# A change to a kernel

A Trainium2 kernel in raw Bass. Each change is traced through the code before it is run; then its result is given, and at the end why.

## The inputs

The reference program's inputs, by name, type and shape:

~~~text
x: float32 [512, 768]
src: int32 [8704]
dst: int32 [8704]
edge_type_3: int32 [8704]
edge_type_4: int32 [8704]
L0_gnn_W1: float32 [768, 6144]
L0_gnn_a_src1: float32 [8, 768]
L0_gnn_a_dst1: float32 [8, 768]
L0_gnn_b1: float32 [6144]
L0_gnn_W2: float32 [6144, 768]
L0_gnn_a_src2: float32 [1, 768]
L0_gnn_a_dst2: float32 [1, 768]
L0_gnn_b2: float32 [768]
L1_gnn_W1: float32 [3, 768, 768]
L1_gnn_q1: float32 [768, 4]
L1_gnn_k1: float32 [768, 4]
L1_gnn_b1: float32 [768]
L1_gnn_W2: float32 [3, 768, 768]
L1_gnn_q2: float32 [768, 1]
L1_gnn_k2: float32 [768, 1]
L1_gnn_b2: float32 [768]
L2_gnn_W1: float32 [4, 768, 768]
L2_gnn_root1: float32 [768, 768]
L2_gnn_b1: float32 [768]
L2_gnn_W2: float32 [4, 768, 768]
L2_gnn_root2: float32 [768, 768]
L2_gnn_b2: float32 [768]
L2_gnn_W3: float32 [4, 768, 768]
L2_gnn_root3: float32 [768, 768]
L2_gnn_b3: float32 [768]
L3_gnn_W1: float32 [768, 768]
L3_gnn_b1: float32 [768]
L3_gnn_W2: float32 [768, 768]
L3_gnn_b2: float32 [768]
~~~

## The kernel

This version passes the check below. Parts that the changes do not touch are left out, as marked.

~~~python
from contextlib import ExitStack
import concourse.bass as bass
import numpy as np
from concourse import mybir
F32 = mybir.dt.float32
F32R = mybir.dt.float32r
BF16 = mybir.dt.bfloat16
F16 = mybir.dt.float16
I16 = mybir.dt.int16
I32 = mybir.dt.int32
ALU = mybir.AluOpType
ACT = mybir.ActivationFunctionType
P = 128
N = 512
D = 768
E = 8704
NB = N // P
KB = D // P
HW = D // 2
HEADS0 = 8
HEADS1 = 4
REL3 = 3
REL4 = 4
CH = E // P
NEG = -1.0e30
EPS_SOFTMAX = 1e-16
EPS_NORM = 1e-5
SLOPE = 0.2
GROUPS = [(0, 24), (24, 46), (46, CH)]
PACK = 2.0 ** -12
SHIFT = -0.375
ROUND = 1.5 * 2.0 ** 23
PAIRS = [(1, 0, 1, 0, 1), (1, 2, 3, 2, 3), (0, 0, 1, 4, 5)]
SLOT3 = 4
TOTAL = 7
BIG = 4096.0
def count_edges(nc, edges, counts, masks, flag):
    with ExitStack() as ctx:
        def sb(name, shape, dt):
            return ctx.enter_context(nc.sbuf_tensor(name, shape, dt))
        def sem(name):
            return ctx.enter_context(nc.semaphore(name))
        edge_i = sb("edge_i", [P, 4, CH], I32)
        edge_f = sb("edge_f", [P, 4, CH], F32)
        first = sb("first", [P, CH], F32)
        weight = sb("weight", [P, len(PAIRS), CH], F32)
        node_i = sb("node_i", [P, N], I32)
        node_f = sb("node_f", [P, N], F16)
        src_hot = sb("src_hot", [P, 2, N], BF16)
        dst_hot = sb("dst_hot", [P, 2, N], BF16)
        packed = sb("packed", [P, NB, N], F32)
        whole = sb("whole", [P, NB, N], F32)
        sum_a = sb("sum_a", [P, NB, N], F32)
        sum_b = sb("sum_b", [P, NB, N], F32)
        total = sb("total", [P, NB, N], F32)
        rel_a = sb("rel_a", [P, NB, N], F32)
        rel_b = sb("rel_b", [P, NB, N], F32)
        rel_c = sb("rel_c", [P, NB, N], F32)
        out16 = sb("out16", [P, 2, NB, N], I16)
        mask = sb("mask", [P, 4, NB, N], BF16)
        most = sb("most", [P, 1], F32)
        most_row = sb("most_row", [1, 1], F32)
        flag_i = sb("flag_i", [1, 1], I32)
        ident = sb("ident_c", [P, P], F32)
        ps = ctx.enter_context(nc.psum_tensor("count_ps", [P, 2, NB, N], F32))
        edges_in = sem("edges_in")
        setup = sem("setup")
        iota_done = sem("iota_done")
        ident_done = sem("ident_done")
        hot_ready = sem("hot_ready")
        hot_used = sem("hot_used")
        tile_read = sem("tile_read")
        unpack = sem("unpack")
        unpacked = sem("unpacked")
        out16_ready = sem("out16_ready")
        stored = sem("stored")
        all_done = sem("all_done")
        turned = sem("turned")
        mask_read = sem("mask_read")
        most_ready = sem("most_ready")
        flag_ready = sem("flag_ready")
        chunk_end = []
        for pair in range(len(PAIRS)):
            for lo, hi in GROUPS:
                chunk_end.append(CH * pair + hi)
        block = ctx.enter_context(nc.Block())
        @block.sync
        def _(sp):
            sp.dma_start(edge_i[:], edges).then_inc(edges_in, 16)
            done = 0
            for pair, (_, _, _, slot_a, slot_b) in enumerate(PAIRS):
                for half, slot in enumerate((slot_a, slot_b)):
                    done += 1
                    sp.wait_ge(out16_ready, done)
                    sp.dma_start(counts[slot], out16[:, half]).then_inc(stored, 16)
            for half, slot in enumerate((SLOT3 + 2, TOTAL)):
                done += 1
                sp.wait_ge(out16_ready, done)
                sp.dma_start(counts[slot], out16[:, half]).then_inc(stored, 16)
            for r in range(4):
                sp.wait_ge(mask_read, NB * (r + 1))
                sp.dma_start(masks[r], mask[:, r]).then_inc(stored, 16)
            sp.wait_ge(flag_ready, 1)
            sp.dma_start(flag, flag_i[:]).then_inc(stored, 16)
            sp.wait_ge(stored, 16 * (done + 5))
        @block.gpsimd
        def _(pool):
            nc.gpsimd.iota(node_i[:], pattern=[[1, N]], base=0, channel_multiplier=0).then_inc(iota_done, 1)
            nc.gpsimd.memset(ident[:], 0.0).then_inc(unpack, 1)
            pool.wait_ge(unpack, 1)
            nc.gpsimd.affine_select(out=ident[:], in_=ident[:], compare_op=ALU.not_equal, fill=1.0, base=0,
                                    pattern=[[-1, P]], channel_multiplier=1).then_inc(ident_done, 1)
            steps = [1]
            def step(ins):
                steps[0] += 1
                ins.then_inc(unpack, 1)
                pool.wait_ge(unpack, steps[0])
            group = 0
            for pair in range(len(PAIRS)):
                for g in range(len(GROUPS)):
                    group += 1
                    pool.wait_ge(tile_read, NB * group)
                    step(nc.gpsimd.tensor_scalar(whole[:], packed[:], ROUND, -ROUND, ALU.add, ALU.add))
                    if g == 0:
                        step(nc.gpsimd.tensor_tensor(sum_a[:], packed[:], whole[:], ALU.subtract))
                        nc.gpsimd.tensor_copy(sum_b[:], whole[:]).then_inc(unpacked, 1)
                        pool.wait_ge(unpacked, group)
                    else:
                        step(nc.gpsimd.tensor_tensor(packed[:], packed[:], whole[:], ALU.subtract))
                        step(nc.gpsimd.tensor_tensor(sum_b[:], sum_b[:], whole[:], ALU.add))
                        nc.gpsimd.tensor_tensor(sum_a[:], sum_a[:], packed[:], ALU.add).then_inc(unpacked, 1)
                        pool.wait_ge(unpacked, group)
                keep_a, keep_b = (rel_a, rel_b) if pair == 2 else (sum_a, sum_b)
                step(nc.gpsimd.tensor_scalar(keep_a[:], sum_a[:], -SHIFT * len(GROUPS), 1.0 / PACK, ALU.add, ALU.mult))
                if pair == 2:
                    step(nc.gpsimd.tensor_copy(rel_b[:], sum_b[:]))
                if pair:
                    pool.wait_ge(stored, 32 * pair)
                nc.gpsimd.tensor_copy(out16[:, 0], keep_a[:]).then_inc(out16_ready, 1)
                nc.gpsimd.tensor_copy(out16[:, 1], keep_b[:]).then_inc(out16_ready, 1)
                if pair == 0:
                    step(nc.gpsimd.tensor_tensor(total[:], sum_a[:], sum_b[:], ALU.add))
                elif pair == 1:
                    step(nc.gpsimd.tensor_tensor(total[:], total[:], sum_a[:], ALU.add))
                    step(nc.gpsimd.tensor_tensor(total[:], total[:], sum_b[:], ALU.add))
            step(nc.gpsimd.tensor_tensor(rel_c[:], total[:], rel_a[:], ALU.subtract))
            step(nc.gpsimd.tensor_tensor(rel_c[:], rel_c[:], rel_b[:], ALU.subtract))
            pool.wait_ge(stored, 32 * len(PAIRS))
            nc.gpsimd.tensor_copy(out16[:, 0], rel_c[:]).then_inc(out16_ready, 1)
            nc.gpsimd.tensor_copy(out16[:, 1], total[:]).then_inc(out16_ready, 1)
        @block.scalar
        def _(act):
            for group, end in enumerate(chunk_end):
                act.wait_ge(hot_used, end)
                if group:
                    act.wait_ge(unpacked, group)
                for m in range(NB):
                    nc.scalar.activation(packed[:, m], ps[:, group % 2, m], ACT.Copy, bias=SHIFT).then_inc(tile_read, 1)
        @block.vector
        def _(dve):
            n = [0]
            def step(ins):
                n[0] += 1
                ins.then_inc(setup, 1)
                dve.wait_ge(setup, n[0])
            dve.wait_ge(iota_done, 1)
            nc.vector.tensor_copy(node_f[:], node_i[:]).then_inc(setup, 1)
            n[0] += 1
            dve.wait_ge(edges_in, 16)
            step(nc.vector.tensor_copy(edge_f[:], edge_i[:]))
            for pair, (kinds, type_a, type_b, _, _) in enumerate(PAIRS):
                kind = edge_f[:, 2 + kinds, :]
                step(nc.vector.tensor_scalar(first[:], kind, float(type_a), PACK, ALU.is_equal, ALU.mult))
                step(nc.vector.scalar_tensor_tensor(weight[:, pair, :], kind, float(type_b), first[:],
                                                    ALU.is_equal, ALU.add))
            def one_hot(chunk, pair, c, half):
                nc.vector.tensor_scalar(src_hot[:, half], node_f[:], edge_f[:, 0, bass.ds(c, 1)], None, ALU.is_equal)
                nc.vector.tensor_scalar(dst_hot[:, half], node_f[:], edge_f[:, 1, bass.ds(c, 1)],
                                        weight[:, pair, bass.ds(c, 1)], ALU.is_equal, ALU.mult).then_inc(hot_ready, 1)
            for pair in range(len(PAIRS)):
                for g, (lo, hi) in enumerate(GROUPS):
                    start = lo
                    if pair == 0 and g == 0:
                        one_hot(0, pair, 0, 0)
                        one_hot(1, pair, 1, 1)
                        start = 2
                    with dve.Fori(0, (hi - start) // 2) as i:
                        c = i * 2 + start
                        for half in range(2):
                            dve.wait_ge(hot_used, c + (CH * pair + half - 1))
                            one_hot(c, pair, c + half, half)
            dve.wait_ge(out16_ready, 8)
            nc.vector.tensor_reduce(most[:], total[:], mybir.AxisListType.XY, ALU.max).then_inc(most_ready, 1)
            for t in range(4 * NB):
                dve.wait_ge(turned, t + 1)
                nc.vector.tensor_scalar(mask[:, t // NB, t % NB], ps[:, 0, t % NB], 0.0, NEG,
                                        ALU.is_equal, ALU.mult).then_inc(mask_read, 1)
            dve.wait_ge(turned, 4 * NB + 1)
            step(nc.vector.tensor_reduce(most_row[:], ps[0:1, 1, 0, 0:P], mybir.AxisListType.X, ALU.max))
            nc.vector.tensor_scalar(flag_i[:], most_row[:], BIG, None, ALU.is_ge).then_inc(flag_ready, 1)
        @block.tensor
        def _(pe):
            group = 0
            for pair in range(len(PAIRS)):
                for lo, hi in GROUPS:
                    bank = group % 2
                    if group >= 2:
                        pe.wait_ge(tile_read, NB * (group - 1))
                    def chunk(number, half, first, last):
                        pe.wait_ge(hot_ready, number + 1)
                        for m in range(NB):
                            mm = nc.tensor.matmul(ps[:, bank, m], src_hot[:, half, m * P:(m + 1) * P],
                                                  dst_hot[:, half], start=first, stop=last, skip_group_check=True)
                        mm.then_inc(hot_used, 1)
                    base = CH * pair
                    chunk(base + lo, 0, True, False)
                    chunk(base + lo + 1, 1, False, False)
                    with pe.Fori(0, (hi - lo - 4) // 2) as i:
                        c = i * 2 + (lo + 2)
                        chunk(c + base, 0, False, False)
                        chunk(c + (base + 1), 1, False, False)
                    chunk(base + hi - 2, 0, False, False)
                    chunk(base + hi - 1, 1, False, True)
                    group += 1
            pe.wait_ge(out16_ready, 8)
            pe.wait_ge(ident_done, 1)
            pe.wait_ge(tile_read, NB * group)
            for t, table in enumerate((total, rel_a, rel_b, rel_c)):
                for m in range(NB):
                    if t:
                        pe.wait_ge(mask_read, NB * (t - 1) + m + 1)
                    for s in range(NB):
                        mm = nc.tensor.transpose(ps[:, 0, m, s * P:(s + 1) * P], table[:, s, m * P:(m + 1) * P], ident[:])
                    mm.then_inc(turned, 1)
            pe.wait_ge(most_ready, 1)
            nc.tensor.transpose(ps[0:1, 1, 0, 0:P], most[:], ident[:]).then_inc(turned, 1)
WEIGHT_BLOCKS = 2 * HEADS0 + 2 * REL3 + 3 * (REL4 + 1) + 2
NORM_AT = (1, 2, 5, 7)
B_ROW_AT = (1, 2, 5, 7)
SD_AT = (1, 2, 3, 5)
HEAD_STEPS = 39
PIECES = [(0, slice(0, P)), (1, slice(0, 64)), (1, slice(64, P)), (2, slice(0, P)),
          (3, slice(0, P)), (4, slice(0, 64)), (4, slice(64, P)), (5, slice(0, P))]
def graph_layers(nc, x, weights, attn0, attn1, attn2, bias_cols, bias_rows, counts, masks, flag, kept, out):
    PASSES = 2 * WEIGHT_BLOCKS
    with ExitStack() as ctx:
        def sb(name, shape, dt):
            return ctx.enter_context(nc.sbuf_tensor(name, shape, dt))
        def sem(name):
            return ctx.enter_context(nc.semaphore(name))
# ... lines 251 to 257 left out
        mask = sb("edge_mask", [P, NB, N], BF16)
# ... lines 259 to 264 left out
        ident = sb("ident", [P, P], F32)
# ... lines 266 to 297 left out
        ps = ctx.enter_context(nc.psum_tensor("ps", [P, 8, N], F32))
# ... lines 299 to 341 left out
        step = sem("step")
# ... lines 343 to 350 left out
        @block.sync
        def _(sp):
            for p in range(3):
                sp.dma_start(w_raw[:, p], weights[0, p]).then_inc(raw_in[p], 16)
            with sp.Fori(1, PASSES) as j:
                for p in range(3):
                    sp.wait_ge(w_low, j * 3 + (p - 2))
                    sp.dma_start(w_raw[:, p], weights[bass.ds(j, 1), p]).then_inc(raw_in[p], 16)
        @block.gpsimd
        def _(pool):
            nc.gpsimd.memset(ident[:], 0.0).then_inc(consts, 1)
            nc.gpsimd.memset(ones_f, 1.0).then_inc(consts, 1)
            pool.wait_ge(consts, 2)
            nc.gpsimd.affine_select(out=ident[:], in_=ident[:], compare_op=ALU.not_equal, fill=1.0, base=0,
                                    pattern=[[-1, P]], channel_multiplier=1).then_inc(consts, 1)
            with pool.Fori(0, PASSES // 2) as i:
                for slot in range(2):
                    for p in range(3):
                        pool.wait_ge(w_high, i * 6 + (3 * slot + p + 1))
                        nc.gpsimd.tensor_tensor(w_pair[:, slot, 1, 2 * p:2 * p + 2, :], w_raw[:, p],
                                                w_pair[:, slot, 0, 2 * p:2 * p + 2, :].bitcast(F32),
                                                ALU.subtract).then_inc(w_low, 1)
        @block.tensor
        def _(pe):
            def product(j, m, left, free, value):
                pe.wait_ge(free, value)
                for k in range(KB):
                    if m == 0 and k % 2 == 0:
                        pe.wait_ge(w_low, j * 3 + (k // 2 + 1))
                    for a, b in ((0, 0), (0, 1), (1, 0)):
                        mm = nc.tensor.matmul(ps[:, m, 0:HW], left[:, a, k, m * P:(m + 1) * P], w_pair[:, slot_of[0], b, k, :],
                                              start=(k == 0 and a + b == 0), stop=(k == KB - 1 and a == 1))
                mm.then_inc(prod_done, 1)
            slot_of = [0]
            def turn_small(table, width):
                for m in range(NB):
                    mm = nc.tensor.transpose(ps[0:width, 6, m * P:(m + 1) * P], table[:, m, :], ident[:])
                mm.then_inc(misc_done, 1)
            def spread_source():
                nc.tensor.matmul(ps[:, 7, :], ones[0:2, :], q_rows[0:2, :], start=True, stop=True).then_inc(misc_done, 1)
            def spread_uv():
                nc.tensor.matmul(ps[:, 7, :], pick[:, 0, :], q_rows[:], start=True, stop=True)
                nc.tensor.matmul(ps[:, 6, :], pick[:, 1, :], q_rows[:], start=True, stop=True).then_inc(misc_done, 1)
            def turn(count):
                for f in range(KB):
                    if f >= 2:
                        pe.wait_ge(turn_lo, count + f - 1)
                    for m in range(NB):
                        mm = nc.tensor.transpose(ps[:, 4 + f % 2, m * P:(m + 1) * P], acc[:, m, f * P:(f + 1) * P], ident[:])
                    mm.then_inc(turn_done, 1)
            pe.wait_ge(consts, 5)
            pe.wait_ge(small_in, 32)
# ... lines 403 to 405 left out
            def head(h, parity, j_rows, j_out, with_next, with_last):
# ... lines 407 to 446 left out
                for s in range(NB):
                    for a in range(2):
                        mm = nc.tensor.matmul(ps[:, 6, :], ones[:], prob[:, a, s, :], start=(s + a == 0), stop=(s + a == NB))
                mm.then_inc(misc_done, 1)
                pe.wait_ge(rows_ready, h * 8 + 8)
                for f in range(KB):
                    if with_last or f >= 2:
                        pe.wait_ge(agg_read, h * 6 + (f - 1))
                    for s in range(NB):
                        for a, b in ((0, 0), (0, 1), (1, 0)):
                            mm = nc.tensor.matmul(ps[:, 4 + f % 2, :], rows[parity][:, a, s, f * P:(f + 1) * P], prob[:, b, s, :],
                                                  start=(s + a + b == 0), stop=(s == NB - 1 and a == 1))
                    mm.then_inc(agg_done, 1)
            def out_product(x_head, j, before):
                pe.wait_ge(x_lo, x_head * 10 + 10)
# ... lines 462 to 490 left out
            def row_sums(source, weights_of, first_sem, first_value, units):
                for m in range(NB):
                    for s in range(NB):
                        for a in range(2):
                            mm = nc.tensor.matmul(ps[:, 5, 2 * m:2 * m + 2], weights_of[:, a, s, m * P:(m + 1) * P], ones[:, 0:2],
                                                  start=(s + a == 0), stop=(s + a == NB))
                mm.then_inc(misc_done, 1)
                for u in range(8):
                    n, m = u // 4, u % 4
# ... lines 500 to 503 left out
                    for s in range(NB):
                        for a, b in ((0, 0), (0, 1), (1, 0)):
                            mm = nc.tensor.matmul(ps[:, m, 0:HW], weights_of[:, a, s, m * P:(m + 1) * P],
                                                  source[:, b, s, n * HW:(n + 1) * HW],
                                                  start=(s + a + b == 0), stop=(s == NB - 1 and a == 1))
                    mm.then_inc(row_done, 1)
            pe.wait_ge(x_lo, 84)
            pe.wait_ge(rows_split, NB)
# ... lines 512 to 514 left out
            def max_round(kc_count, q_count, part):
                if part == 0:
                    pe.wait_ge(kc_ready, kc_count)
                    turn_small(kc, 2)
                else:
                    pe.wait_ge(q_ready, q_count)
                    spread_source()
# ... lines 522 to 541 left out
            for g in range(REL3 * HEADS1):
# ... lines 543 to 551 left out
                for s in range(NB):
# ... lines 553 to 560 left out
                    for c in range(2):
                        f = chunk0 + c
                        for a, b in ((0, 0), (0, 1), (1, 0)):
                            mm = nc.tensor.matmul(ps[:, 2 * (h % 2) + c, :], rows[r][:, a, s, f * P:(f + 1) * P], prob[:, b, s, :],
                                                  start=(begin and a + b == 0), stop=(end and a == 1))
                    mm.then_inc(p_used, 1)
            pe.wait_ge(x_lo, 140)
            for r in range(REL3):
# ... lines 569 to 579 left out
            def uv_round(r, x_count):
                pe.wait_ge(uv_ready, 11)
                pe.wait_ge(vb_ready, 21 + r)
                turn_small(uvc[:, r, 0], 4)
                pe.wait_ge(q_ready, 46 + r)
                pe.wait_ge(x_pre, x_count)
                spread_uv()
# ... lines 587 to 599 left out
            turn(2 * KB)
            def edge_sums(number, cnt):
                pe.wait_ge(cnt_lo, cnt)
                for f in range(KB):
# ... lines 604 to 612 left out
                    for s in range(NB):
                        for a in range(2):
                            if s + a:
                                mm = nc.tensor.matmul(bank, rows[0][:, a, s, f * P:(f + 1) * P], prob[:, 0, s, :],
                                                      start=False, stop=(s + a == NB))
                    mm.then_inc(edge_done, 1)
            def degrees(spread_only):
                for s in range(NB):
                    for a in range(2):
                        mm = nc.tensor.matmul(ps[:, 6, :], ones[:], prob[:, a, s, :], start=(s + a == 0), stop=(s + a == NB))
                if not spread_only:
                    for m in range(NB):
                        for s in range(NB):
                            for a in range(2):
                                mm = nc.tensor.matmul(ps[:, 7, 2 * m:2 * m + 2], prob[:, a, s, m * P:(m + 1) * P], ones[:, 0:2],
                                                      start=(s + a == 0), stop=(s + a == NB))
                mm.then_inc(misc_done, 1)
            def layer_product(j, left, added):
                for u in range(8):
                    n, m = u // 4, u % 4
                    slot_of[0] = n
                    product(j + n, m, left, acc_added, added + 4 * n - 4 + m + 1)
# ... lines 635 to 668 left out
        def _(act):
            def copy(dst, src):
                return nc.scalar.activation(dst, src, ACT.Copy)
            def split_high(j, slot, wait=True):
                for p in range(3):
                    act.wait_ge(raw_in[p], j * 16 + 16)
                    if p == 0 and wait:
                        act.wait_ge(prod_done, j * 4 - 4)
                    copy(w_pair[:, slot, 0, 2 * p:2 * p + 2, :], w_raw[:, p]).then_inc(w_high, 1)
            def copy_tile(j, m, q, first=False):
                act.wait_ge(prod_done, j * 4 + (m + 1))
                if not first:
                    act.wait_ge(rows_ready, q - 1)
                copy(hv[:, m % 2], ps[:, m, 0:HW]).then_inc(tile_copied, 1)
            def copy_rows(count, width):
                act.wait_ge(misc_done, count)
                copy(q_rows[0:width, :], ps[0:width, 6, :]).then_inc(q_ready, 1)
            def copy_v(count):
                act.wait_ge(misc_done, count)
                copy(v_bc[:], ps[:, 6, :]).then_inc(vb_ready, 1)
            def exponential(w, slot, bias):
                act.wait_ge(x_pre, w + 1)
                nc.scalar.activation(xt[:, slot], xt[:, slot], ACT.Exp, bias=bias).then_inc(x_exp, 1)
            def high(w, slot, dst, part=slice(0, P)):
                act.wait_ge(x_mid, w + 1)
                copy(dst, xt[part, slot]).then_inc(x_hi, 1)
            def turn(count):
                for f in range(KB):
                    act.wait_ge(turn_done, count + f + 1)
                    copy(cols_x[:, 0, f, :], ps[:, 4 + f % 2, :]).then_inc(turn_hi, 1)
            act.dma_start(acc[:], x).then_inc(res_in, 16)
            act.dma_start(b_cols[:], bias_cols).then_inc(small_in, 16)
            act.dma_start(flag_sb[:], flag).then_inc(small_in, 16)
            act.dma_start(vec, attn0[0:1].partition_broadcast(P)).then_inc(vec_in, 16)
            act.dma_start(count16[0], counts[TOTAL]).then_inc(cnt_in, 16)
            act.dma_start(mask[:], masks[0]).then_inc(mask_in, 16)
            split_high(0, 0, wait=False)
            split_high(1, 1, wait=False)
# ... lines 707 to 856 left out
            def edge_high(number, dst):
                for f in range(KB):
                    t = number * KB + f
                    act.wait_ge(y_done, t + 1)
                    copy(dst[:, 0, f, :], xt[:, f % 2]).then_inc(y_hi, 1)
# ... lines 862 to 900 left out
            def mark(ins):
                local[0] += 1
                ins.then_inc(step, 1)
            def wait_steps():
                dve.wait_ge(step, base[0] + local[0])
            def wait_all_but_one():
                dve.wait_ge(step, base[0] + (local[0] - 1))
            def sub(dst, a, b):
                return nc.vector.tensor_tensor(dst, a, b, ALU.subtract)
            def add(dst, a, b):
                return nc.vector.tensor_tensor(dst, a, b, ALU.add)
            def copy(dst, src):
                return nc.vector.tensor_copy(dst, src)
            def dot(scratch, a, b, start, total):
                return nc.vector.tensor_tensor_reduce(out=scratch, in0=a, in1=b, scale=1.0, scalar=start,
                                                      op0=ALU.mult, op1=ALU.add, accum_out=total)
            def f32(ap):
                return ap.bitcast(F32)
            def turn(count):
                for f in range(KB):
                    dve.wait_ge(turn_hi, count + f + 1)
                    sub(cols_x[:, 1, f, :], ps[:, 4 + f % 2, :], f32(cols_x[:, 0, f, :])).then_inc(turn_lo, 1)
# ... lines 923 to 936 left out
            def source_columns(term, scaled):
                mark(nc.vector.tensor_copy(kc[:, :, 0].bitcast(F32R), term))
                if scaled is not None:
                    nc.vector.tensor_scalar(scaled[0], term, 1.0 - SLOPE, None, ALU.mult)
                    nc.vector.tensor_scalar(scaled[1], term, SLOPE, None, ALU.mult)
                wait_steps()
                sub(kc[:, :, 1], term, kc[:, :, 0]).then_inc(kc_ready, 1)
# ... lines 944 to 953 left out
            def leaky(z):
                wait_steps()
                mark(nc.vector.scalar_tensor_tensor(z, z, SLOPE, z, ALU.mult, ALU.max))
                wait_steps()
# ... lines 958 to 966 left out
            def exponent(w, slot, source, first=False):
                if not first:
                    dve.wait_ge(x_lo, w - 1)
                nc.vector.scalar_tensor_tensor(xt[:, slot], ps[:, 7, :], source, v_bc[:], ALU.add, ALU.max).then_inc(x_pre, 1)
            def weigh(w, slot, count):
                dve.wait_ge(x_exp, w + 1)
                nc.vector.scalar_tensor_tensor(xt[:, slot], xt[:, slot], 1.0, count, ALU.min, ALU.mult).then_inc(x_mid, 1)
            def low(w, slot, dst, high, part=slice(0, P)):
                dve.wait_ge(x_hi, w + 1)
                sub(dst, xt[part, slot], f32(high)).then_inc(x_lo, 1)
            def elu_start(w, read, slot, bank, bias, part=slice(0, P)):
                dve.wait_ge(x_lo, w - 1)
                nc.vector.tensor_tensor(yt[part, slot], bank[part], r_den[part], ALU.mult).then_inc(agg_read, 1)
                dve.wait_ge(agg_read, read + 1)
                nc.vector.tensor_scalar(xt[part, slot], yt[part, slot], bias, 0.0, ALU.add, ALU.min).then_inc(x_pre, 1)
            def elu_end(w, slot, bias, part=slice(0, P)):
                mark(nc.vector.tensor_scalar(yt[part, slot], yt[part, slot], bias, 0.0, ALU.add, ALU.max))
                wait_steps()
                dve.wait_ge(x_exp, w + 1)
                nc.vector.scalar_tensor_tensor(xt[part, slot], xt[part, slot], -1.0, yt[part, slot],
                                               ALU.add, ALU.add).then_inc(x_mid, 1)
            def denominators(bank):
                mark(nc.vector.tensor_scalar(r_den[:], bank, EPS_SOFTMAX, None, ALU.add))
                wait_steps()
                nc.vector.reciprocal(r_den[:], r_den[:]).then_inc(rd_done, 1)
# ... lines 992 to 1005 left out
            def rows_tile(x_head, parity, u):
                split_tile(x_head * 8 + u, u % 4, u // 4, rows[parity],
                           [(vec[:, v], al[:, parity, v]) for v in range(2)])
# ... lines 1009 to 1023 left out
            def small_uv(h, parity, first=False):
                target = al[:, parity, 1]
                maxima(h * 5 + 2, mx, h + 1, None if first else h * 10)
                mark(add(mx[:], mx[:], target))
                leaky(mx[:])
                u_and_v(target, mx[:], uv[:, 0], uv[:, 1], [uvc[:, 0, 0, :, i] for i in range(4)]).then_inc(uv_ready, 1)
# ... lines 1030 to 1074 left out
            def split_rows(last_added=None):
                for m in range(NB):
                    mark(copy(rows[0][:, 0, m, :], acc[:, m, :]))
                wait_steps()
                for m in range(NB):
                    sub(rows[0][:, 1, m, :], acc[:, m, :], f32(rows[0][:, 0, m, :])).then_inc(rows_split, 1)
# ... lines 1081 to 1166 left out
            def scale_sources(r, heads):
                span = slice(0, heads)
                for i, by in enumerate((1.0 - SLOPE, SLOPE)):
                    nc.vector.tensor_scalar(ks1[:, i, r, span], al1[:, 0, r, span], by, None, ALU.mult)
# ... lines 1171 to 1253 left out
            def count_low(number, src):
                dve.wait_ge(cnt_hi, number)
                sub(prob[:, 1], src, f32(prob[:, 0])).then_inc(cnt_lo, 1)
# ... lines 1257 to 1307 left out
            def split_scaled():
                for m in range(NB):
                    mark(nc.vector.tensor_scalar(acc[:, m, :], acc[:, m, :], zc[:, 1, m:m + 1], None, ALU.mult))
                wait_steps()
                split_rows()
# ... lines 1313 to 1334 left out
def kernel(**inputs):
# ... lines 1336 to 1341 left out
    order = [first0[:, 0], first0[:, 1]]
# ... lines 1343 to 1363 left out
    dram = {name: nc.dram_tensor(name, v.shape, mybir.dt.from_np(v.dtype), kind="ExternalInput").ap()
            for name, v in arrays.items()}
    out = nc.dram_tensor("out", [P, NB, D], F32, kind="ExternalOutput").ap()
    counts = nc.dram_tensor("counts", [8, P, NB, N], I16).ap()
    masks = nc.dram_tensor("masks", [4, P, NB, N], BF16).ap()
    flag = nc.dram_tensor("flag", [1, 1], I32).ap()
    kept = nc.dram_tensor("kept", [P, NB, D], F32).ap()
# ... lines 1371 to 1376 left out
~~~

## The check

Each version is built for the chip and then run in the instruction-level simulator with its race detector on. The run must end, and the outputs must be finite and agree with the reference within bounds. A version can fail by a data race, a semaphore race, a deadlock, NaN or inf, wrong values, a read of memory that it has not written, or a refusal by the build. The simulator fills memory that was never written with NaN and refuses most reads of bytes that still belong to an earlier tile. The race detector takes semaphore waits and drains, with what follows from them, as order. Queue order serves between TensorE's matmuls and transposes, except in the row-tile case below; on another engine it does not order a compute instruction's write after an earlier compute instruction's read, whatever the distance. It also counts as data races, when nothing orders them, two engines on one PSUM bank and 32-partition quadrant, reads included; two matmuls from different row tiles of one tiling mode into one bank and quadrant; and two Pool instructions in which different Q7 cores both read or both write the same 16 partitions, the cores being counted from each operand's start partition. A wait on an engine's compute instruction covers its earlier compute instructions. Most reads of SBUF or PSUM bytes last written under another tensor's name are refused, padding included.

## Change 1, to the kernel above

~~~diff
--- before.py
+++ after.py
@@ -26,7 +26,7 @@
 EPS_SOFTMAX = 1e-16
 EPS_NORM = 1e-5
 SLOPE = 0.2
-GROUPS = [(0, 24), (24, 46), (46, CH)]
+GROUPS = [(0, 24), (24, 48), (48, CH)]
 PACK = 2.0 ** -12
 SHIFT = -0.375
 ROUND = 1.5 * 2.0 ** 23
@@ -40,29 +40,32 @@
             return ctx.enter_context(nc.sbuf_tensor(name, shape, dt))
         def sem(name):
             return ctx.enter_context(nc.semaphore(name))
+        most_chunks = max(hi - lo for lo, hi in GROUPS)
         edge_i = sb("edge_i", [P, 4, CH], I32)
         edge_f = sb("edge_f", [P, 4, CH], F32)
         first = sb("first", [P, CH], F32)
         weight = sb("weight", [P, len(PAIRS), CH], F32)
         node_i = sb("node_i", [P, N], I32)
         node_f = sb("node_f", [P, N], F16)
-        src_hot = sb("src_hot", [P, 2, N], BF16)
-        dst_hot = sb("dst_hot", [P, 2, N], BF16)
-        packed = sb("packed", [P, NB, N], F32)
-        whole = sb("whole", [P, NB, N], F32)
-        sum_a = sb("sum_a", [P, NB, N], F32)
-        sum_b = sb("sum_b", [P, NB, N], F32)
+        src_hot = sb("src_hot", [P, CH, N], BF16)
+        dst_hot = sb("dst_hot", [P, most_chunks, N], BF16)
+        packed = sb("packed", [P, 2, NB, N], F32)
+        whole = sb("whole", [P, 2, NB, N], F32)
+        sum_a = sb("sum_a", [P, 2, NB, N], F32)
+        sum_b = sb("sum_b", [P, 2, NB, N], F32)
         total = sb("total", [P, NB, N], F32)
-        rel_a = sb("rel_a", [P, NB, N], F32)
-        rel_b = sb("rel_b", [P, NB, N], F32)
         rel_c = sb("rel_c", [P, NB, N], F32)
-        out16 = sb("out16", [P, 2, NB, N], I16)
-        mask = sb("mask", [P, 4, NB, N], BF16)
+        out16 = sb("out16", [P, 4, NB, N], I16)
         most = sb("most", [P, 1], F32)
         most_row = sb("most_row", [1, 1], F32)
         flag_i = sb("flag_i", [1, 1], I32)
-        ident = sb("ident_c", [P, P], F32)
+        ident_f = sb("ident_f", [P, P], F32)
+        ident_b = sb("ident_b", [P, P], BF16)
+        has_edge = src_hot[:, 0:4 * NB]
+        mask = src_hot[:, 4 * NB:8 * NB]
         ps = ctx.enter_context(nc.psum_tensor("count_ps", [P, 2, NB, N], F32))
+        def turned_tile(t, m):
+            return ps[:, (t + 1) % 2, m].bitcast(BF16)[:, 0:N]
         edges_in = sem("edges_in")
         setup = sem("setup")
         iota_done = sem("iota_done")
@@ -70,92 +73,127 @@
         hot_ready = sem("hot_ready")
         hot_used = sem("hot_used")
         tile_read = sem("tile_read")
-        unpack = sem("unpack")
+        rounded = sem("rounded")
+        summed = sem("summed")
         unpacked = sem("unpacked")
+        scaled = sem("scaled")
+        total_done = sem("total_done")
         out16_ready = sem("out16_ready")
+        pairs_stored = sem("pairs_stored")
         stored = sem("stored")
-        all_done = sem("all_done")
+        last_whole = sem("last_whole")
+        last_part = sem("last_part")
+        last_b = sem("last_b")
+        last_a = sem("last_a")
+        c_part = sem("c_part")
+        c_ready = sem("c_ready")
+        has_ready = sem("has_ready")
         turned = sem("turned")
-        mask_read = sem("mask_read")
+        mask_act = sem("mask_act")
+        mask_dve = sem("mask_dve")
         most_ready = sem("most_ready")
         flag_ready = sem("flag_ready")
-        chunk_end = []
-        for pair in range(len(PAIRS)):
-            for lo, hi in GROUPS:
-                chunk_end.append(CH * pair + hi)
+        spans = [(CH * pair + lo, CH * pair + hi) for pair in range(len(PAIRS)) for lo, hi in GROUPS]
+        per_pair = len(GROUPS)
+        last = len(spans) - 1
         block = ctx.enter_context(nc.Block())
         @block.sync
         def _(sp):
             sp.dma_start(edge_i[:], edges).then_inc(edges_in, 16)
-            done = 0
-            for pair, (_, _, _, slot_a, slot_b) in enumerate(PAIRS):
-                for half, slot in enumerate((slot_a, slot_b)):
-                    done += 1
-                    sp.wait_ge(out16_ready, done)
-                    sp.dma_start(counts[slot], out16[:, half]).then_inc(stored, 16)
-            for half, slot in enumerate((SLOT3 + 2, TOTAL)):
-                done += 1
-                sp.wait_ge(out16_ready, done)
-                sp.dma_start(counts[slot], out16[:, half]).then_inc(stored, 16)
-            for r in range(4):
-                sp.wait_ge(mask_read, NB * (r + 1))
-                sp.dma_start(masks[r], mask[:, r]).then_inc(stored, 16)
+            order = [(PAIRS[0][4], 1), (PAIRS[0][3], 0), (PAIRS[1][4], 1), (PAIRS[1][3], 0), (TOTAL, 3),
+                     (PAIRS[2][4], 1), (PAIRS[2][3], 0), (SLOT3 + 2, 2)]
+            for done, (slot, half) in enumerate(order):
+                sp.wait_ge(out16_ready, done + 1)
+                sp.dma_start(counts[slot], out16[:, half]).then_inc(pairs_stored if done < 4 else stored, 16)
+            for r, (ready, value) in enumerate(((mask_act, NB), (mask_dve, NB), (mask_act, 2 * NB), (mask_dve, 2 * NB))):
+                sp.wait_ge(ready, value)
+                sp.dma_start(masks[r], mask[:, r * NB:(r + 1) * NB]).then_inc(stored, 16)
             sp.wait_ge(flag_ready, 1)
             sp.dma_start(flag, flag_i[:]).then_inc(stored, 16)
-            sp.wait_ge(stored, 16 * (done + 5))
+            sp.wait_ge(pairs_stored, 16 * 4)
+            sp.wait_ge(stored, 16 * (len(order) - 4 + 5))
         @block.gpsimd
         def _(pool):
             nc.gpsimd.iota(node_i[:], pattern=[[1, N]], base=0, channel_multiplier=0).then_inc(iota_done, 1)
-            nc.gpsimd.memset(ident[:], 0.0).then_inc(unpack, 1)
-            pool.wait_ge(unpack, 1)
-            nc.gpsimd.affine_select(out=ident[:], in_=ident[:], compare_op=ALU.not_equal, fill=1.0, base=0,
+            nc.gpsimd.memset(ident_f[:], 0.0).then_inc(summed, 1)
+            pool.wait_ge(summed, 1)
+            nc.gpsimd.affine_select(out=ident_f[:], in_=ident_f[:], compare_op=ALU.not_equal, fill=1.0, base=0,
                                     pattern=[[-1, P]], channel_multiplier=1).then_inc(ident_done, 1)
-            steps = [1]
-            def step(ins):
-                steps[0] += 1
-                ins.then_inc(unpack, 1)
-                pool.wait_ge(unpack, steps[0])
-            group = 0
-            for pair in range(len(PAIRS)):
-                for g in range(len(GROUPS)):
-                    group += 1
-                    pool.wait_ge(tile_read, NB * group)
-                    step(nc.gpsimd.tensor_scalar(whole[:], packed[:], ROUND, -ROUND, ALU.add, ALU.add))
-                    if g == 0:
-                        step(nc.gpsimd.tensor_tensor(sum_a[:], packed[:], whole[:], ALU.subtract))
-                        nc.gpsimd.tensor_copy(sum_b[:], whole[:]).then_inc(unpacked, 1)
-                        pool.wait_ge(unpacked, group)
+            steps = 1
+            for group in range(last):
+                pair, g = divmod(group, per_pair)
+                slot = group % 2
+                pool.wait_ge(rounded, group + 1)
+                if g == 0:
+                    if pair == 2:
+                        pool.wait_ge(total_done, 1)
+                    nc.gpsimd.tensor_tensor(sum_a[:, pair % 2], packed[:, slot], sum_b[:, pair % 2],
+                                            ALU.subtract).then_inc(unpacked, 1)
+                else:
+                    nc.gpsimd.tensor_tensor(packed[:, slot], packed[:, slot], whole[:, slot], ALU.subtract).then_inc(summed, 1)
+                    pool.wait_ge(unpacked, group)
+                    nc.gpsimd.tensor_tensor(sum_b[:, pair % 2], sum_b[:, pair % 2], whole[:, slot], ALU.add).then_inc(summed, 1)
+                    steps += 2
+                    pool.wait_ge(summed, steps)
+                    nc.gpsimd.tensor_tensor(sum_a[:, pair % 2], sum_a[:, pair % 2], packed[:, slot],
+                                            ALU.add).then_inc(unpacked, 1)
+                if g == per_pair - 1:
+                    pool.wait_ge(scaled, pair + 1)
+                    if pair == 0:
+                        nc.gpsimd.tensor_tensor(total[:], sum_a[:, 0], sum_b[:, 0], ALU.add).then_inc(total_done, 1)
                     else:
-                        step(nc.gpsimd.tensor_tensor(packed[:], packed[:], whole[:], ALU.subtract))
-                        step(nc.gpsimd.tensor_tensor(sum_b[:], sum_b[:], whole[:], ALU.add))
-                        nc.gpsimd.tensor_tensor(sum_a[:], sum_a[:], packed[:], ALU.add).then_inc(unpacked, 1)
-                        pool.wait_ge(unpacked, group)
-                keep_a, keep_b = (rel_a, rel_b) if pair == 2 else (sum_a, sum_b)
-                step(nc.gpsimd.tensor_scalar(keep_a[:], sum_a[:], -SHIFT * len(GROUPS), 1.0 / PACK, ALU.add, ALU.mult))
-                if pair == 2:
-                    step(nc.gpsimd.tensor_copy(rel_b[:], sum_b[:]))
-                if pair:
-                    pool.wait_ge(stored, 32 * pair)
-                nc.gpsimd.tensor_copy(out16[:, 0], keep_a[:]).then_inc(out16_ready, 1)
-                nc.gpsimd.tensor_copy(out16[:, 1], keep_b[:]).then_inc(out16_ready, 1)
-                if pair == 0:
-                    step(nc.gpsimd.tensor_tensor(total[:], sum_a[:], sum_b[:], ALU.add))
-                elif pair == 1:
-                    step(nc.gpsimd.tensor_tensor(total[:], total[:], sum_a[:], ALU.add))
-                    step(nc.gpsimd.tensor_tensor(total[:], total[:], sum_b[:], ALU.add))
-            step(nc.gpsimd.tensor_tensor(rel_c[:], total[:], rel_a[:], ALU.subtract))
-            step(nc.gpsimd.tensor_tensor(rel_c[:], rel_c[:], rel_b[:], ALU.subtract))
-            pool.wait_ge(stored, 32 * len(PAIRS))
-            nc.gpsimd.tensor_copy(out16[:, 0], rel_c[:]).then_inc(out16_ready, 1)
-            nc.gpsimd.tensor_copy(out16[:, 1], total[:]).then_inc(out16_ready, 1)
+                        pool.wait_ge(total_done, 1)
+                        nc.gpsimd.tensor_tensor(total[:], total[:], sum_a[:, 1], ALU.add).then_inc(summed, 1)
+                        steps += 1
+                        pool.wait_ge(summed, steps)
+                        nc.gpsimd.tensor_tensor(total[:], total[:], sum_b[:, 1], ALU.add).then_inc(total_done, 1)
+            pool.wait_ge(total_done, 2)
+            for m in range(NB):
+                pool.wait_ge(last_b, m + 1)
+                nc.gpsimd.tensor_tensor(rel_c[:, m], total[:, m], sum_b[:, 0, m], ALU.subtract).then_inc(c_part, 1)
+            for m in range(NB):
+                pool.wait_ge(c_part, m + 1)
+                pool.wait_ge(scaled, 2 + m + 1)
+                nc.gpsimd.tensor_tensor(rel_c[:, m], rel_c[:, m], sum_a[:, 0, m], ALU.subtract).then_inc(c_ready, 1)
         @block.scalar
         def _(act):
-            for group, end in enumerate(chunk_end):
+            def copy(dst, src, bias=0.0, scale=1.0):
+                return nc.scalar.activation(dst, src, ACT.Copy, bias=bias, scale=scale)
+            to_count = dict(scale=1.0 / PACK, bias=-SHIFT * per_pair / PACK)
+            for group, (_, end) in enumerate(spans):
                 act.wait_ge(hot_used, end)
-                if group:
+                if group >= 2:
+                    act.wait_ge(unpacked, group - 1)
+                for m in range(NB):
+                    copy(packed[:, group % 2, m], ps[:, group % 2, m], bias=SHIFT).then_inc(tile_read, 1)
+                pair = group // per_pair - 1
+                if pair >= 0 and group % per_pair == 0:
                     act.wait_ge(unpacked, group)
-                for m in range(NB):
-                    nc.scalar.activation(packed[:, m], ps[:, group % 2, m], ACT.Copy, bias=SHIFT).then_inc(tile_read, 1)
+                    copy(sum_a[:, pair], sum_a[:, pair], **to_count).then_inc(scaled, 1)
+                    if pair:
+                        act.wait_ge(pairs_stored, 32)
+                    copy(out16[:, 1], sum_b[:, pair]).then_inc(out16_ready, 1)
+                    act.wait_ge(scaled, pair + 1)
+                    copy(out16[:, 0], sum_a[:, pair]).then_inc(out16_ready, 1)
+                if group == last - 1:
+                    act.wait_ge(total_done, 2)
+                    copy(out16[:, 3], total[:]).then_inc(out16_ready, 1)
+            for m in range(NB):
+                act.wait_ge(turned, m + 1)
+                copy(mask[:, m], turned_tile(0, m), scale=-NEG, bias=NEG).then_inc(mask_act, 1)
+            act.wait_ge(pairs_stored, 64)
+            for m in range(NB):
+                act.wait_ge(last_a, m + 1)
+                copy(sum_a[:, 0, m], sum_a[:, 0, m], **to_count).then_inc(scaled, 1)
+            act.wait_ge(last_b, NB)
+            copy(out16[:, 1], sum_b[:, 0]).then_inc(out16_ready, 1)
+            act.wait_ge(scaled, 2 + NB)
+            copy(out16[:, 0], sum_a[:, 0]).then_inc(out16_ready, 1)
+            for m in range(NB):
+                act.wait_ge(turned, NB + m + 1)
+                copy(mask[:, 2 * NB + m], turned_tile(1, m), scale=-NEG, bias=NEG).then_inc(mask_act, 1)
+            act.wait_ge(c_ready, NB)
+            copy(out16[:, 2], rel_c[:]).then_inc(out16_ready, 1)
         @block.vector
         def _(dve):
             n = [0]
@@ -163,9 +201,10 @@
                 n[0] += 1
                 ins.then_inc(setup, 1)
                 dve.wait_ge(setup, n[0])
+            dve.wait_ge(ident_done, 1)
+            nc.vector.tensor_copy(ident_b[:], ident_f[:]).then_inc(ident_done, 1)
             dve.wait_ge(iota_done, 1)
-            nc.vector.tensor_copy(node_f[:], node_i[:]).then_inc(setup, 1)
-            n[0] += 1
+            step(nc.vector.tensor_copy(node_f[:], node_i[:]))
             dve.wait_ge(edges_in, 16)
             step(nc.vector.tensor_copy(edge_f[:], edge_i[:]))
             for pair, (kinds, type_a, type_b, _, _) in enumerate(PAIRS):
@@ -173,67 +212,99 @@
                 step(nc.vector.tensor_scalar(first[:], kind, float(type_a), PACK, ALU.is_equal, ALU.mult))
                 step(nc.vector.scalar_tensor_tensor(weight[:, pair, :], kind, float(type_b), first[:],
                                                     ALU.is_equal, ALU.add))
-            def one_hot(chunk, pair, c, half):
-                nc.vector.tensor_scalar(src_hot[:, half], node_f[:], edge_f[:, 0, bass.ds(c, 1)], None, ALU.is_equal)
-                nc.vector.tensor_scalar(dst_hot[:, half], node_f[:], edge_f[:, 1, bass.ds(c, 1)],
+            def one_hot(pair, c, slot):
+                if pair == 0:
+                    nc.vector.tensor_scalar(src_hot[:, bass.ds(c, 1)], node_f[:], edge_f[:, 0, bass.ds(c, 1)], None, ALU.is_equal)
+                nc.vector.tensor_scalar(dst_hot[:, bass.ds(slot, 1)], node_f[:], edge_f[:, 1, bass.ds(c, 1)],
                                         weight[:, pair, bass.ds(c, 1)], ALU.is_equal, ALU.mult).then_inc(hot_ready, 1)
-            for pair in range(len(PAIRS)):
-                for g, (lo, hi) in enumerate(GROUPS):
-                    start = lo
-                    if pair == 0 and g == 0:
-                        one_hot(0, pair, 0, 0)
-                        one_hot(1, pair, 1, 1)
-                        start = 2
-                    with dve.Fori(0, (hi - start) // 2) as i:
-                        c = i * 2 + start
-                        for half in range(2):
-                            dve.wait_ge(hot_used, c + (CH * pair + half - 1))
-                            one_hot(c, pair, c + half, half)
-            dve.wait_ge(out16_ready, 8)
+            def round_group(group):
+                pair, g = divmod(group, per_pair)
+                dve.wait_ge(tile_read, NB * (group + 1))
+                if g == 0 and pair == 2:
+                    dve.wait_ge(total_done, 1)
+                    dve.wait_ge(out16_ready, 2)
+                nc.vector.tensor_scalar(sum_b[:, pair % 2] if g == 0 else whole[:, group % 2], packed[:, group % 2],
+                                        ROUND, -ROUND, ALU.add, ALU.add).then_inc(rounded, 1)
+            for group, (begin, end) in enumerate(spans):
+                pair = group // per_pair
+                lo = begin - CH * pair
+                with dve.Fori(0, (end - begin) // 2) as i:
+                    for half in range(2):
+                        if group:
+                            dve.wait_ge(hot_used, i * 2 + (spans[group - 1][0] + half + 1))
+                        one_hot(pair, i * 2 + (lo + half), i * 2 + half)
+                if group:
+                    round_group(group - 1)
+            dve.wait_ge(hot_used, spans[last][0])
+            dve.wait_ge(total_done, 2)
+            for m in range(NB):
+                nc.vector.tensor_scalar(has_edge[:, m], total[:, m], 1.0, None, ALU.min).then_inc(has_ready, 1)
             nc.vector.tensor_reduce(most[:], total[:], mybir.AxisListType.XY, ALU.max).then_inc(most_ready, 1)
-            for t in range(4 * NB):
-                dve.wait_ge(turned, t + 1)
-                nc.vector.tensor_scalar(mask[:, t // NB, t % NB], ps[:, 0, t % NB], 0.0, NEG,
-                                        ALU.is_equal, ALU.mult).then_inc(mask_read, 1)
+            slot = last % 2
+            for m in range(NB):
+                dve.wait_ge(tile_read, NB * last + m + 1)
+                nc.vector.tensor_scalar(whole[:, slot, m], packed[:, slot, m], ROUND, -ROUND, ALU.add, ALU.add).then_inc(last_whole, 1)
+            dve.wait_ge(unpacked, last)
+            for m in range(NB):
+                dve.wait_ge(last_whole, m + 1)
+                nc.vector.tensor_tensor(packed[:, slot, m], packed[:, slot, m], whole[:, slot, m], ALU.subtract).then_inc(last_part, 1)
+            for m in range(NB):
+                dve.wait_ge(last_part, m + 1)
+                nc.vector.tensor_tensor(sum_a[:, 0, m], sum_a[:, 0, m], packed[:, slot, m], ALU.add).then_inc(last_a, 1)
+            for m in range(NB):
+                nc.vector.tensor_tensor(sum_b[:, 0, m], sum_b[:, 0, m], whole[:, slot, m], ALU.add).then_inc(last_b, 1)
+            for m in range(NB):
+                dve.wait_ge(last_b, m + 1)
+                nc.vector.tensor_scalar(has_edge[:, NB + m], sum_b[:, 0, m], 1.0, None, ALU.min).then_inc(has_ready, 1)
+            for m in range(NB):
+                dve.wait_ge(scaled, 2 + m + 1)
+                nc.vector.tensor_scalar(has_edge[:, 2 * NB + m], sum_a[:, 0, m], 1.0, None, ALU.min).then_inc(has_ready, 1)
+            for m in range(NB):
+                dve.wait_ge(c_ready, m + 1)
+                nc.vector.tensor_scalar(has_edge[:, 3 * NB + m], rel_c[:, m], 1.0, None, ALU.min).then_inc(has_ready, 1)
+            for t, row in ((2, 1), (3, 3)):
+                for m in range(NB):
+                    dve.wait_ge(turned, NB * t + m + 1)
+                    nc.vector.tensor_scalar(mask[:, NB * row + m], turned_tile(t, m), 1.0, -NEG,
+                                            ALU.subtract, ALU.mult).then_inc(mask_dve, 1)
             dve.wait_ge(turned, 4 * NB + 1)
             step(nc.vector.tensor_reduce(most_row[:], ps[0:1, 1, 0, 0:P], mybir.AxisListType.X, ALU.max))
             nc.vector.tensor_scalar(flag_i[:], most_row[:], BIG, None, ALU.is_ge).then_inc(flag_ready, 1)
         @block.tensor
         def _(pe):
-            group = 0
-            for pair in range(len(PAIRS)):
-                for lo, hi in GROUPS:
-                    bank = group % 2
-                    if group >= 2:
-                        pe.wait_ge(tile_read, NB * (group - 1))
-                    def chunk(number, half, first, last):
-                        pe.wait_ge(hot_ready, number + 1)
-                        for m in range(NB):
-                            mm = nc.tensor.matmul(ps[:, bank, m], src_hot[:, half, m * P:(m + 1) * P],
-                                                  dst_hot[:, half], start=first, stop=last, skip_group_check=True)
-                        mm.then_inc(hot_used, 1)
-                    base = CH * pair
-                    chunk(base + lo, 0, True, False)
-                    chunk(base + lo + 1, 1, False, False)
-                    with pe.Fori(0, (hi - lo - 4) // 2) as i:
-                        c = i * 2 + (lo + 2)
-                        chunk(c + base, 0, False, False)
-                        chunk(c + (base + 1), 1, False, False)
-                    chunk(base + hi - 2, 0, False, False)
-                    chunk(base + hi - 1, 1, False, True)
-                    group += 1
-            pe.wait_ge(out16_ready, 8)
-            pe.wait_ge(ident_done, 1)
-            pe.wait_ge(tile_read, NB * group)
-            for t, table in enumerate((total, rel_a, rel_b, rel_c)):
-                for m in range(NB):
-                    if t:
-                        pe.wait_ge(mask_read, NB * (t - 1) + m + 1)
+            for group, (begin, end) in enumerate(spans):
+                bank = group % 2
+                lo = begin % CH
+                if group >= 2:
+                    pe.wait_ge(tile_read, NB * (group - 1))
+                def chunk(index, start, stop):
+                    pe.wait_ge(hot_ready, index + (begin + 1))
+                    for m in range(NB):
+                        mm = nc.tensor.matmul(ps[:, bank, m], src_hot[:, bass.ds(index + lo, 1), m * P:(m + 1) * P],
+                                              dst_hot[:, bass.ds(index, 1)], start=start, stop=stop, skip_group_check=True)
+                    mm.then_inc(hot_used, 1)
+                chunk(0, True, False)
+                with pe.Fori(0, (end - begin - 2) // 2) as i:
+                    chunk(i * 2 + 1, False, False)
+                    chunk(i * 2 + 2, False, False)
+                chunk(end - begin - 1, False, True)
+            pe.wait_ge(ident_done, 2)
+            for t in range(4):
+                for m in range(NB):
+                    if t == 0:
+                        pe.wait_ge(tile_read, NB * last)
+                    elif t == 1:
+                        pe.wait_ge(tile_read, NB * (last + 1))
+                    else:
+                        pe.wait_ge(mask_act, NB * (t - 2) + m + 1)
+                    pe.wait_ge(has_ready, NB * (t + 1))
                     for s in range(NB):
-                        mm = nc.tensor.transpose(ps[:, 0, m, s * P:(s + 1) * P], table[:, s, m * P:(m + 1) * P], ident[:])
+                        mm = nc.tensor.transpose(turned_tile(t, m)[:, s * P:(s + 1) * P],
+                                                 has_edge[:, NB * t + s, m * P:(m + 1) * P], ident_b[:])
                     mm.then_inc(turned, 1)
             pe.wait_ge(most_ready, 1)
-            nc.tensor.transpose(ps[0:1, 1, 0, 0:P], most[:], ident[:]).then_inc(turned, 1)
+            pe.wait_ge(mask_dve, 1)
+            nc.tensor.transpose(ps[0:1, 1, 0, 0:P], most[:], ident_f[:]).then_inc(turned, 1)
 WEIGHT_BLOCKS = 2 * HEADS0 + 2 * REL3 + 3 * (REL4 + 1) + 2
 NORM_AT = (1, 2, 5, 7)
 B_ROW_AT = (1, 2, 5, 7)
~~~

### Trace

1. Hunks in diff order.
 - `GROUPS` becomes (0,24), (24,48), (48,68), with CH = 68.
 - Buffers: `src_hot` grows to 68 slots and `dst_hot` to 24. `packed`, `whole`, `sum_a` and `sum_b` become double, and `out16` has four halves. `rel_a` and `rel_b` go. `ident_f` and `ident_b` come. `has_edge` and `mask` become views of `src_hot`, and `turned_tile` is a BF16 view of PSUM.
 - Semaphores: `unpack` and `mask_read` are replaced by `rounded`, `summed`, `scaled`, `total_done`, `pairs_stored`, `last_*`, `c_*`, `has_ready`, `mask_act` and `mask_dve`.
 - SP: new store order, two store semaphores.
 - Pool: groups 0..7 accumulate, then `rel_c`.
 - ACT: reads PSUM, scales, writes `out16` and two masks.
 - DVE: one-hots, rounding, the last group, `has_edge`, two masks and the flag.
 - PE: slot-indexed matmuls, then bf16 transposes.

2. Space. In bytes per partition: edges 2176, `first` and `weight` 1088, nodes 3072, `src_hot` 69632, `dst_hot` 24576, four double tables 65536, `total` and `rel_c` 16384, `out16` 16384, identities 768, small ones 12. The sum is 199628, plus slight padding. The Trainium skill (SBUF) gives about 208 KiB usable, 212992 bytes, so about 13 KiB stays free. PSUM is 16 KiB, as before.

3. Packing. A group holds at most 24 * 128 = 3072 edges. `a * 2^-12 - 0.375` then reaches 0.375, below 0.5, so rounding still returns b. Values under 4096 with 12 fraction bits fit fp32. ACT scales by 4096 with bias 0.375 * 3 * 4096 = 4608, which is the old `(sum_a + 1.125) * 4096`, and is exact.

4. One-hot slots. The spans are 0-24, 24-48, 48-68, 68-92, 92-116, 116-136, 136-160, 160-184, 184-204. Group 1, i = 0, half 0 waits `hot_used` >= 1 and overwrites slot 0 after chunk 0. A middle trip, group 3, index 20, waits 20 + 48 + 1 = 69. Group 2 had no slot 20; its last reader was chunk 44. The wait covers that, but needs chunk 68 of the same group. Does this block? DVE has already raised `hot_ready` to 88, and PE needs `tile_read` >= 8, which ACT gives for groups 0 and 1 without `unpacked`. Index 23 waits 72, equally reachable. Group 6, index 20 waits 137; PE needs `tile_read` >= 20, so ACT group 4, which needs `unpacked` 3, given after `round_group(2)`. No cycle. In the last group, index 19 waits 180.

5. PE indices. For 24 chunks: 0, eleven trips covering 1..22, then 23. For 20: 0, nine trips covering 1..18, then 19. Source slots are `index + lo`; pair 0 filled all 68 before pair 1 reads them. The `hot_ready` increment follows both writes. `[P, 1, N]` operands carry the same 512 elements per partition as `node_f`; whether the builder objects to the extra unit dimension is not shown.

6. `packed` and `whole`. ACT group g waits `unpacked` >= g - 1, so Pool has finished group g - 2, in the same slot. DVE's reading of that slot precedes Pool through `rounded`. DVE then writes `whole` after `tile_read`, inheriting this. With g = 2 the value is 1; with g = 8 it is 7. Both slots are protected.

7. Pool sums. Group 1 raises `summed` from 1 to 3 and waits 3; before touching `sum_b` it waits `unpacked` 1. Group 2 waits 5. The first `total` add in pair 1 raises the count by one and waits for it. `total_done` 1 orders pair 0's write before pair 1's. `scaled` 1 and 2 come from ACT at groups 3 and 6, whose `unpacked` waits are 3 and 6. Pool waits at the end of groups 2 and 5. `round_group(2)` and `round_group(5)` precede these and do not need them, so both complete.

8. Reuse of `sum_a[:, 0]` and `sum_b[:, 0]` by pair 2. Could ACT still be copying pair 0? `round_group(6)` waits `total_done` 1 and `out16_ready` 2. The latter is pair 0's second copy, so both copies are over; Pool reaches its write through `rounded` 7. Closed for both tables.

9. `out16`. The ready order is pair 0 b, a; pair 1 b, a; total at group 7; pair 2 b, a; `rel_c`. The SP list has the same order and halves 1,0,1,0,3,1,0,2. ACT overwrites pair 0's halves after `pairs_stored` 32. Could DMA 3's partial increments fill that 32? The Trainium skill (DMA) warns of two transfers in flight sharing a semaphore, but DMA 3 needs `out16_ready` 3, raised after this wait. Later 64 requires all four. The final `stored` is 16 * 9: four counts, four masks, one flag.

10. Views in `src_hot`. DVE writes slots 0..15 after `hot_used` 184. Group 8 reads slots 48..67 only, and group 7's slots 24..47 are finished. Masks lie in 16..31, disjoint from both live ranges. The tensor name is the same, so `has_edge` bytes are written under it before transposes, each gated by `has_ready` 4, 8, 12, 16.

11. Last group. DVE rounds `packed[:, 0, m]` after `tile_read` 33..36, then waits `unpacked` 8, so Pool group 7 is complete. `last_whole` orders the in-place subtraction and `last_part` orders the add. ACT rescales after `last_a`; `has_edge` reads `sum_a` after `scaled` 3..6. Pool makes `rel_c` after `last_b`, with `c_part` and `scaled` before its second subtraction. `total` is not written again.

12. PSUM in the tail. t = 0 uses bank half 1 after `tile_read` 32, while ACT may read group 8 from half 0: different banks. t = 1 waits 36. t = 2 tile m waits `mask_act` m + 1; t = 3 waits 4 + m + 1. These cover ACT's reading of the same tiles. The fp32 transpose of `most` waits `mask_dve` 1, DVE's read of the t = 2, m = 0 tile in that bank. Bf16 output matches bf16 input, unit step, 128 even elements starting on word boundaries, which the Trainium skill (PSUM) says land properly. No accumulation follows.

13. Mask values. For 0 or 1, ACT gives `1e30 * h - 1e30`: -1e30 or 0. DVE gives `(h - 1) * 1e30`, the same. t order is total, b, a, c; ACT puts t = 1 in row 2, DVE puts t = 2 in row 1 and t = 3 in row 3. SP's four waits match rows 0..3.

14. Tail progress. ACT first needs `turned` 1..4, which needs `has_ready` 4, raised before DVE depends on ACT. DVE reaches `has_ready` 8 without `scaled`. ACT then scales, Pool yields `c_ready`, DVE reaches 16, PE finishes, flag follows. `ident_done` has two incrementers, but DVE's follows Pool's through its wait, so PE's 2 has one meaning.

15. Weighing. No ordering fault, wrong slot or hang was found. The riskiest new access is `sum_b[:, 0]` overwritten for pair 2, closed by `dve.wait_ge(out16_ready, 2)` with `total_done` 1; the `src_hot` overlay is closed by `dve.wait_ge(hot_used, spans[last][0])`. The forecast is a pass, with residual doubt on builder acceptance of the unit dimension and the BF16 view.

Verdict before the run: it passes the check (chance of passing: 84 in 100).

### Result

The version passed the check.

## Why change 1 passed

A near version failed with a semaphore race:

~~~text
SemaphoreRace: Activation (I-229) waits for semaphore $113 stored >= 64, which can be met by SP (I-58) (incremented it to 48), SP (I-60) (incremented it to 64) and also by SP (I-60) (incremented it to 64), SP (I-62) (incremented it to 80): on hardware the wait may pass after either.
~~~

From that version to this one:

~~~diff
--- before.py
+++ after.py
@@ -80,4 +80,5 @@
         total_done = sem("total_done")
         out16_ready = sem("out16_ready")
+        pairs_stored = sem("pairs_stored")
         stored = sem("stored")
         last_whole = sem("last_whole")
@@ -104,5 +105,5 @@
             for done, (slot, half) in enumerate(order):
                 sp.wait_ge(out16_ready, done + 1)
-                sp.dma_start(counts[slot], out16[:, half]).then_inc(stored, 16)
+                sp.dma_start(counts[slot], out16[:, half]).then_inc(pairs_stored if done < 4 else stored, 16)
             for r, (ready, value) in enumerate(((mask_act, NB), (mask_dve, NB), (mask_act, 2 * NB), (mask_dve, 2 * NB))):
                 sp.wait_ge(ready, value)
@@ -110,5 +111,6 @@
             sp.wait_ge(flag_ready, 1)
             sp.dma_start(flag, flag_i[:]).then_inc(stored, 16)
-            sp.wait_ge(stored, 16 * (len(order) + 5))
+            sp.wait_ge(pairs_stored, 16 * 4)
+            sp.wait_ge(stored, 16 * (len(order) - 4 + 5))
         @block.gpsimd
         def _(pool):
@@ -170,5 +172,5 @@
                     copy(sum_a[:, pair], sum_a[:, pair], **to_count).then_inc(scaled, 1)
                     if pair:
-                        act.wait_ge(stored, 32)
+                        act.wait_ge(pairs_stored, 32)
                     copy(out16[:, 1], sum_b[:, pair]).then_inc(out16_ready, 1)
                     act.wait_ge(scaled, pair + 1)
@@ -180,5 +182,5 @@
                 act.wait_ge(turned, m + 1)
                 copy(mask[:, m], turned_tile(0, m), scale=-NEG, bias=NEG).then_inc(mask_act, 1)
-            act.wait_ge(stored, 64)
+            act.wait_ge(pairs_stored, 64)
             for m in range(NB):
                 act.wait_ge(last_a, m + 1)
~~~

The easiest place to break was ACT's reuse of `out16[:, 1]` and `out16[:, 0]` for pair 2. Those bytes are the sources of the third and fourth count stores. ACT raises `out16_ready` to 5 with `copy(out16[:, 3], total[:])` before it waits for those stores, so SP can have the fifth store in flight with them.

In the near version all these stores increment `stored`, and ACT waited `stored` >= 64. The message says this can be met by I-58 and I-60, or by I-60 and I-62. The counts 48, 64 and 80 make these likely the third, fourth and fifth stores. The rule is in the message, and the Trainium skill's DMA page gives the mechanism: each store posts its 16 increments in parts, so two in flight can fill one count early.

Here `then_inc(pairs_stored if done < 4 else stored, 16)` leaves exactly four stores on `pairs_stored`. Its total is 64, so `act.wait_ge(pairs_stored, 64)` needs every increment. The wait for 32 has no later store in flight: the third needs `out16_ready` 3, raised after it. In the earlier kernel, Pool likewise waited `stored` >= `32 * pair` before making the next copy that released a store.

On a chip. No chip run of this version is shown, and a pass in the simulator leaves that open.

The trace in hindsight. Step 9 decided it. It asked whether a later transfer could fill 32, answered with `out16_ready` 3, and closed 64 with "Later 64 requires all four". That holds because four stores of 16 make up the whole of `pairs_stored`. The step does not mention that the fifth store may already be in flight then, which is what the near version's run exposed. Recounts agree: 199628 bytes, `hot_used` 69, 137 and 180, `scaled` 3 to 6, and a final `stored` of 16 * 9 = 144. The pass settles the two doubts left in steps 5 and 15: the build takes the unit dimension and the BF16 view of PSUM. No step rested on left-out lines.

To carry over. When a change lets a later DMA be issued before an engine waits for earlier ones on the same semaphore, check that no increment beyond the waited total can be in flight at that wait, unless it is ordered after the increments that the wait counts.
